# A change to a kernel

A Trainium2 kernel in raw Bass. Each change is traced through the code before it is run; then its result is given, and at the end why.

## The inputs

From the reference program:

~~~python
kernel_name = 'mk_adj_resnorm_d4_adj_512_6e130a'
~~~

The reference program's inputs, by name, type and shape:

~~~text
x: float32 [128, 64, 512]
adj: int32 [64, 64]
L0_gnn_W: float32 [512, 1024]
L0_gnn_b: float32 [512]
L1_gnn_W_heads: float32 [4, 512, 512]
L1_gnn_a_heads: float32 [4, 1024]
L1_gnn_W_out: float32 [2048, 512]
L1_gnn_a_out: float32 [1024]
L1_gnn_w1: float32 [512, 512]
L1_gnn_b1: float32 [512]
L1_gnn_w2: float32 [512, 512]
L1_gnn_b2: float32 [512]
L1_gnn_ln_gamma: float32 [512]
L1_gnn_ln_beta: float32 [512]
L2_gnn_W: float32 [512, 512]
L2_gnn_a_src: float32 [512]
L2_gnn_a_dst: float32 [512]
L3_gnn_W: float32 [512, 512]
L3_gnn_a_src: float32 [512]
L3_gnn_a_dst: float32 [512]
~~~

## The kernel

This version passes the check below. Parts that the changes do not touch are left out, as marked.

~~~python
from contextlib import ExitStack
import concourse.bass as bass
from concourse import mybir
F32 = mybir.dt.float32
F32R = mybir.dt.float32r
I32 = mybir.dt.int32
ALU = mybir.AluOpType
ACT = mybir.ActivationFunctionType
AX_X = mybir.AxisListType.X
P = 128
D = 512
KC = D // P
NODES = 64
# ... lines 14 to 19 left out
def ge(eng, sem, value):
    if not isinstance(value, int) or value > 0:
        eng.wait_ge(sem, value)
def capped(n, most):
    return min(n, most) if isinstance(n, int) else n
def split_passes(hi_lhs, lo_lhs, hi_rhs, lo_rhs):
    return ((hi_lhs, hi_rhs), (hi_lhs, lo_rhs), (lo_lhs, hi_rhs))
def product(nc, out, lhs, rhs, chunks, first=True, last=True):
    n = len(chunks)
    for c, (kl, kr) in enumerate(chunks):
        passes = split_passes(lhs[0][:, kl, :], lhs[1][:, kl, :], rhs[0][:, kr, :], rhs[1][:, kr, :])
# ... lines 31 to 53 left out
        self.turned = sb("turned", [P, heads, P])
# ... lines 55 to 57 left out
        self.summed, self.leaky, self.masked = sem("summed"), sem("leaky"), sem("masked")
        self.peaked, self.exp_ready, self.inverted = sem("peaked"), sem("exp_ready"), sem("inverted")
        self.prob_ready, self.turned_done, self.turned_ready = (
            sem("prob_ready"), sem("turned_done"), sem("turned_ready"))
    def pool_zero(self, nc):
        nc.gpsimd.memset(self.turned[:], 0.0).then_inc(self.zeroed, 1)
    def pool_diag(self, nc, pool, t, i64):
        pool.wait_ge(self.f_ready, self.f_parts * t + (self.f_parts + 1) // 2)
        ge(pool, self.scores_done, t)
        shape = [P, self.heads, NODES]
        nc.gpsimd.tensor_tensor(self.diag[:], i64[:, None, :].to_broadcast(shape),
                                self.f[:, 0:self.heads, None].to_broadcast(shape),
                                ALU.mult).then_inc(self.diag_ready, 1)
    def pe_scores(self, nc, pe, t, same_graph):
        pe.wait_ge(self.diag_ready, t + 1)
        ge(pe, self.summed, t)
        nc.tensor.matmul(self.scores_psum, same_graph[:], self.diag[:].rearrange("p h j -> p (h j)"),
                         start=True, stop=True).then_inc(self.scores_done, 1)
# ... lines 76 to 93 left out
    def act_exp(self, nc, act, t):
        ge(act, self.prob_ready, t)
        act.wait_ge(self.peaked, t + 1)
        ge(act, self.inverted, t)
        nc.scalar.activation(self.ex[:, 0, :], self.e2[:, 0, :], ACT.Exp, bias=self.peak[:],
                             accum_out=self.total[:]).then_inc(self.exp_ready, 1)
    def dve_after_exp(self, nc, dve, t):
        dve.wait_ge(self.exp_ready, t + 1)
        ge(dve, self.prob_ready, t)
        nc.vector.reciprocal(self.inv[:], self.total[:]).then_inc(self.inverted, 1)
# ... lines 104 to 111 left out
    def pe_turn(self, nc, pe, t, ident):
        pe.wait_ge(self.prob_ready, t + 1)
        ge(pe, self.turned_ready, 2 * t)
        for h in range(self.heads):
            ins = nc.tensor.transpose(self.turned_psum[:, h, :],
                                      self.prob[:, h, :, :].rearrange("p g j -> p (g j)"), ident[:])
        ins.then_inc(self.turned_done, 1)
# ... lines 119 to 125 left out
class HeadAttention:
    def __init__(self, nc, mem, ctx, name, kept, diag, ones, mask):
        def sb(n, shape, dt=F32):
            return mem.enter_context(nc.sbuf_tensor(f"{name}_{n}", shape, dt))
        def sem(n):
            return ctx.enter_context(nc.semaphore(f"{name}_{n}"))
# ... lines 132 to 141 left out
        self.turned = sb("turned", [P, 2, HEADS, NODES])
# ... lines 143 to 146 left out
        self.summed, self.leaky, self.masked = sem("summed"), sem("leaky"), sem("masked")
        self.peaked, self.shifted, self.exp_ready = sem("peaked"), sem("shifted"), sem("exp_ready")
        self.totalled, self.inverted, self.prob_ready = sem("totalled"), sem("inverted"), sem("prob_ready")
        self.turned_done, self.turned_ready = sem("turned_done"), sem("turned_ready")
    def pool_diag(self, nc, pool, t, p, j, i64):
# ... lines 152 to 161 left out
        nc.gpsimd.tensor_tensor(self.diag, i64[:, None, :].to_broadcast(shape),
                                self.f_halves[:, :, None].bitcast(F32).to_broadcast(shape),
                                ALU.mult).then_inc(self.diag_ready, 1)
    def pe_scores(self, nc, pe, t, same_graph):
        pe.wait_ge(self.diag_ready, t + 1)
        ge(pe, self.summed, t)
        for half in range(2):
            ins = nc.tensor.matmul(self.scores_psum, same_graph[:].bitcast(F32R),
                                   self.diag[:, half * HEADS:(half + 1) * HEADS, :].rearrange("p h j -> p (h j)"),
# ... lines 171 to 182 stand in the diff
        dve.wait_ge(self.leaky, t + 1)
        nc.vector.memset(self.pause[:], 0.0)
        nc.vector.copy_predicated(self.e1, self.mask[:, None, :].to_broadcast(self.shape),
                                  fill[:, 0:1, None].to_broadcast(self.shape)).then_inc(self.masked, 1)
# ... lines 187 to 191 left out
    def act_exp(self, nc, act, t):
        act.wait_ge(self.shifted, t + 1)
        ge(act, self.prob_ready, t)
        ge(act, self.totalled, t)
        nc.scalar.activation(self.ex, self.e1, ACT.Exp).then_inc(self.exp_ready, 1)
    def dve_after_exp(self, nc, dve, t):
        dve.wait_ge(self.exp_ready, t + 1)
        nc.vector.reduce_sum(self.total[:], self.ex, AX_X).then_inc(self.totalled, 1)
        dve.wait_ge(self.totalled, t + 1)
        ge(dve, self.prob_ready, t)
        nc.vector.reciprocal(self.inv[:], self.total[:]).then_inc(self.inverted, 1)
    def pool_prob(self, nc, pool, t):
        pool.wait_ge(self.inverted, t + 1)
        ge(pool, self.turned_done, t)
        for g in range(2):
            ins = nc.gpsimd.tensor_tensor(self.prob[:, :, g, :], self.ex,
                                          self.inv[:, :, None].to_broadcast(self.shape), ALU.mult)
        ins.then_inc(self.prob_ready, 1)
    def pe_turn(self, nc, pe, t, ident):
        pe.wait_ge(self.prob_ready, t + 1)
        ge(pe, self.turned_ready, 2 * t)
        for h in range(HEADS):
            ins = nc.tensor.transpose(self.turned_psum[:, h, :],
                                      self.prob[:, h, :, :].rearrange("p g j -> p (g j)"), ident[:])
        ins.then_inc(self.turned_done, 1)
# ... lines 217 to 222 left out
class Norm:
    def __init__(self, nc, ctx, name, shifted=False):
        def sb(n, shape):
            return ctx.enter_context(nc.sbuf_tensor(f"{name}_{n}", shape, F32))
        def sem(n):
            return ctx.enter_context(nc.semaphore(f"{name}_{n}"))
# ... lines 229 to 271 left out
        self.turned = piece(6 * NODES, P)
        self.f, self.peak, self.total, self.inv = cols[:, 0:2], cols[:, 8:9], cols[:, 16:17], cols[:, 24:25]
        self.zeroed, self.f_ready, self.diag_ready = sem("zeroed"), sem("f_ready"), sem("diag_ready")
        self.scores_done, self.summed, self.leaky = sem("scores_done"), sem("summed"), sem("leaky")
        self.peaked, self.exp_ready, self.inverted = sem("peaked"), sem("exp_ready"), sem("inverted")
        self.gated, self.prob_ready = sem("gated"), sem("prob_ready")
        self.turned_done, self.turned_ready = sem("turned_done"), sem("turned_ready")
    def pool_zero(self, nc):
        nc.gpsimd.memset(self.turned, 0.0).then_inc(self.zeroed, 1)
    def act_exp(self, nc, act, t):
        ge(act, self.prob_ready, t)
        act.wait_ge(self.peaked, t + 1)
        ge(act, self.inverted, t)
        nc.scalar.activation(self.ex[:, 0, :], self.e2[:, 0, :], ACT.Exp, bias=self.peak,
                             accum_out=self.total).then_inc(self.exp_ready, 1)
    def pe_turn(self, nc, pe, t, ident):
        pe.wait_ge(self.prob_ready, t + 1)
        ge(pe, self.turned_ready, 2 * t)
        nc.tensor.transpose(self.turned_psum[:, 0, :], self.prob[:, 0, :, :].rearrange("p g j -> p (g j)"),
                            ident[:]).then_inc(self.turned_done, 1)
# ... lines 292 to 331 left out
def gnn_stack_kernel(nc, x, x_turned, adj, W0T, b0, Wh, ah, Wo, ao, w1, b1, w2, b2, gamma, beta,
                     W2, a2s, a2d, W3, a3s, a3d, out):
    B, N, _ = x.shape
    T = B * N // P
# ... lines 336 to 346 left out
    with ExitStack() as top:
# ... lines 348 to 353 left out
        ident = sb("ident", [P, P])
# ... lines 355 to 357 left out
        same_graph = sb("same_graph", [P, P])
        i64 = sb("i64", [P, NODES])
        norm_consts = sb("norm_consts", [P, 3])
        fill1 = sb("fill1", [P, 1])
# ... lines 362 to 371 left out
        NV = 2 * HEADS
        TR = 2
        kept = w_first[:, TR:KC, :].rearrange("p a (b h n) -> p (a b) h n", b=2, h=HEADS)
        at = HeadAttention(nc, top, top, "ah", kept, diag_halves, ones, mask1)
# ... lines 376 to 378 left out
        big_hi = held.enter_context(nc.sbuf_tensor("big_hi", [P, NQ, D], F32R))
        big_lo = held.enter_context(nc.sbuf_tensor("big_lo", [P, NQ, D], F32R))
# ... lines 381 to 806 left out
        with ExitStack() as ctx:
            early = ExitStack()
            def sb(n, shape, dt=F32):
                return early.enter_context(nc.sbuf_tensor(n, shape, dt))
            def sem(n):
                return ctx.enter_context(nc.semaphore(n))
            def pb(n, shape):
                return ctx.enter_context(nc.psum_tensor(n, shape, F32))
            PAIRS = T // 2
            EARLY = 4
            TAIL = 5 * D + 2 * KC
            xa = [sb(f"xa{j}", [P, D]) for j in range(2)]
            xd = sb("xd", [P, D])
            yT = (sb("yT_hi", [P, 2, KC, 2 * P], F32R), sb("yT_lo", [P, 2, KC, 2 * P], F32R))
# ... lines 821 to 827 left out
            BLK = 32
            b2_col = sb("b2_col", [P, KC])
            ao_row = sb("ao_row", [P, 2, D])
            v_row = sb("v_row", [P, NV, D])
            terms = w_first[:, 0:TR, :]
# ... lines 833 to 840 stand in the diff
            at.turned_psum = shared[:].rearrange("p (h n) -> p h n", h=HEADS)
            ao_ = Attention(nc, early, ctx, "ao", 1, SLOPE_L1, smallp[:, SO:SO + NODES],
                            smallp[:, ST:ST + P].rearrange("p (h n) -> p h n", h=1), mask=mask1)
            a_loaded, v_row_loaded, terms_ready = sem("a_loaded"), sem("v_row_loaded"), sem("terms_ready")
            xa_loaded = [sem(f"xa_loaded{j}") for j in range(2)]
            xd_loaded = sem("xd_loaded")
            agg_done, y_hi_ready, y_lo_ready = sem("agg_done"), sem("y_hi_ready"), sem("y_lo_ready")
            h_done, ex_ready, neg_ready, hv_ready, hT_hi_ready, hT_lo_ready = (
                sem("h_done"), sem("ex_ready"), sem("neg_ready"), sem("hv_ready"), sem("hT_hi_ready"),
                sem("hT_lo_ready"))
            wo_done, who_ready, fo_part, uo_done, exo_ready, nego_ready, att_ready = (
                sem("wo_done"), sem("who_ready"), sem("fo_part"), sem("uo_done"), sem("exo_ready"),
                sem("nego_ready"), sem("att_ready"))
# ... lines 854 to 860 left out
            def late(n, shape, dt=F32):
                return ctx.enter_context(nc.sbuf_tensor(n, shape, dt))
# ... lines 863 to 926 left out
            def pair(p):
                return not isinstance(p, int) or 0 <= p < PAIRS
            def fresh(p):
                return not isinstance(p, int) or 0 < p < PAIRS
            def later(p):
                return not isinstance(p, int) or p > 0
            def by_head(bank):
                return bank.rearrange("p (h c n) -> p h c n", h=2, c=KC)
# ... lines 935 to 956 left out
            def _(sp):
# ... lines 958 to 970 left out
                def load_dots(t):
                    sp.wait_ge(terms_ready, NV * (t - EARLY))
                    sp.dma_start(xd[:], rows(x1_rows, t)).then_inc(xd_loaded, 16)
                def load_agg(p, j):
                    sp.wait_ge(agg_done, 4 * p + 3 + j)
                    sp.dma_start(xa[j][:], rows(x1_rows, 2 * p + 2 + j)).then_inc(xa_loaded[j], 16)
# ... lines 977 to 981 left out
                def store(s, j):
                    store_halves(s, j)
                    store_natural(s, j)
                def store_natural(s, j):
                    sp.wait_ge(nat_made, s + 1)
                    tile = rows(att_rows, s).rearrange("(g a) (c q b) -> q a c g b", a=BLK, q=P // BLK, b=BLK)
                    for q in range(P // BLK):
                        own = nat[j][q * BLK:(q + 1) * BLK, :].rearrange("p (c g b) -> p c g b", c=KC, b=BLK)
# ... lines 990 to 1011 stand in the diff
                        for j in range(2):
                            sp.dma_start(attS[b][part][:, :, j * P:(j + 1) * P].bitcast(F32),
# ... lines 1014 to 1019 left out
                def load_rows(g, k):
                    first = (HEADS + k - 2) * D
# ... lines 1022 to 1083 left out
            def _(pool):
                nc.gpsimd.sem_clear(layer0_sems)
                ao_.pool_zero(nc)
                def products_of(t, p, j, ks):
# ... lines 1088 to 1098 left out
                def split_att(s, j):
# ... lines 1100 to 1105 left out
                    nc.gpsimd.tensor_tensor(attT[:].rearrange("p (c n) -> p c n", c=KC),
                                            attT[:].rearrange("p (c n) -> p c n", c=KC),
                                            b2_col[:, :, None].to_broadcast([P, KC, P]), ALU.add
# ... lines 1109 to 1155 stand in the diff
                    if isinstance(t, int) and t == 0:
                        pool.wait_ge(g.v_loaded, 32)
                    pool.wait_ge(ready, t + 1)
# ... lines 1159 to 1212 left out
                pool.wait_ge(wo_done, 8 * PAIRS)
                run3(pool, step3)
            @block.scalar
            def _(act):
                def dots(t, p, j, ks):
                    for k in ks:
                        if k == 0:
                            ge(act, at.diag_ready, t - 1)
                        if k == HEADS:
                            ge(act, at.summed, t - 1)
# ... lines 1223 to 1235 stand in the diff
                    ge(act, hT_lo_ready, 2 * (k - 1) + half + 1)
                    nc.scalar.activation(ex[half][:], hp[half][:], ACT.Exp).then_inc(ex_ready, 1)
                def h_hi(k, half):
                    act.wait_ge(hv_ready, 2 * k + half + 1)
                    ge(act, wo_done, 2 * (k - 1) + half + 1)
                    nc.scalar.copy(hT[0][:, 2 * half:2 * half + 2, :].rearrange("p c n -> p (c n)"), ex[half][:]
                                   ).then_inc(hT_hi_ready, 1)
# ... lines 1243 to 1248 left out
                def out_exp(s):
                    act.wait_ge(uo_done, s + 1)
                    ge(act, nat_made, s)
                    nc.scalar.activation(attT[:], shared[:], ACT.Exp).then_inc(exo_ready, 1)
                def split_att(s, j, pairs_done):
                    act.wait_ge(att_ready, s + 1)
                    act.wait_ge(ao_.f_ready, 2 * pairs_done)
                    ge(act, att_hi_stored, 16 * s)
                    ge(act, att_stored, 4 * 16 * (s - j))
                    nc.scalar.copy(att_hi[:], attT[:]).then_inc(att_hi_made, 1)
# ... lines 1259 to 1379 stand in the diff
                    ge(act, g.sums_done, t)
                    nc.scalar.copy(g.aggS[0][:], g.agg[:]).then_inc(g.agg_hi_ready, 1)
                def turned3(g, t):
                    ge(act, g.agg_done, t)
                    g.att.act_turned(nc, act, t)
                def dot3(g, t, k):
                    ge(act, (g.att.diag_ready, g.att.summed)[k], t)
# ... lines 1387 to 1399 left out
                def h1_relu(i, r, bank=hp[1]):
                    first, _, _ = halves(i, r)
# ... lines 1402 to 1494 left out
                act.wait_ge(terms_ready, NV * (T - EARLY))
                ao_.act_turned(nc, act, 2 * m + 1)
                normalise3(n_1, 0, z1[:], x2[0][:], x2_ready)
                split_att(2 * m, 0, PAIRS)
                dot3(g2, 0, 0)
                weights_hi(2)
                dot3(g2, 0, 1)
# ... lines 1502 to 1513 stand in the diff
                    dve.wait_ge(ex_ready, 2 * k + half + 1)
                    nc.vector.tensor_scalar(ex[half][:], ex[half][:], 1.0, -1.0, ALU.min, ALU.add
                                            ).then_inc(neg_ready, 1)
                    dve.wait_ge(neg_ready, 2 * k + half + 1)
                    nc.vector.tensor_tensor(ex[half][:], hp[half][:], ex[half][:], ALU.max
                                            ).then_inc(hv_ready, 1)
                def h_lo(k, half):
                    dve.wait_ge(hT_hi_ready, 2 * k + half + 1)
                    own = slice(2 * half, 2 * half + 2)
                    nc.vector.tensor_tensor(hT[1][:, own, :].rearrange("p c n -> p (c n)"), ex[half][:],
                                            hT[0][:, own, :].bitcast(F32).rearrange("p c n -> p (c n)"),
                                            ALU.subtract).then_inc(hT_lo_ready, 1)
                def out_f(s, j, junk=junk, fresh_junk=False):
# ... lines 1527 to 1542 left out
                def out_elu(s):
# ... lines 1544 to 1547 left out
                    nc.vector.tensor_tensor(attT[:], shared[:], attT[:], ALU.max).then_inc(att_ready, 1)
# ... lines 1549 to 1556 left out
                def step(p):
                    m = p - 1
                    k = 4 * p
                    if pair(m):
                        h_lo(k - 1, 1)
                    if pair(p - 2):
# ... lines 1563 to 1633 stand in the diff
                    for c in range(KC):
                        dve.wait_ge(w_hi_parts, k * KC + c + 1)
# ... lines 1636 to 1638 left out
                def agg_lo(g, t):
                    dve.wait_ge(g.agg_hi_ready, t + 1)
                    nc.vector.tensor_tensor(g.aggS[1][:], g.agg[:], g.aggS[0][:].bitcast(F32), ALU.subtract
                                            ).then_inc(g.agg_lo_ready, 1)
                def scores(g, t):
# ... lines 1644 to 1646 left out
                    nc.vector.scalar_tensor_tensor(a.e1[:, 0, :], a.scores_psum, a.f[:, 1:2], bias23[:],
                                                   ALU.add, ALU.add).then_inc(a.summed, 1)
# ... lines 1649 to 1760 left out
                ao_.dve_after_exp(nc, dve, 2 * m + 1)
                dve.wait_ge(rows_loaded, 32)
                first_norm(0, 0)
                dve.wait_ge(terms_ready, NV * (T - EARLY))
# ... lines 1765 to 1767 left out
                first_norm(1, 1)
                weights_lo(2)
# ... lines 1770 to 1801 stand in the diff
                    for j in range(2):
                        if h == 0 and c == 0:
                            ge(pe, who_ready, 2 * (m - 1) + j + 1)
                        own = slice(j * P, (j + 1) * P)
                        w = (HEADS + h) * KC + c
                        passes = split_passes(hT[0][:, c, own], hT[1][:, c, own], big_hi[:, w, :], big_lo[:, w, :])
                        for i, (a, b) in enumerate(passes):
                            ins = nc.tensor.matmul(wop[j][:], a, b, start=h == 0 and c == 0 and i == 0,
                                                   stop=h == HEADS - 1 and c == KC - 1 and i == 2)
                    if c % 2 == 1:
                        ins.then_inc(wo_done, 1)
                def out_sums(s, j):
                    pe.wait_ge(ao_.turned_ready, 2 * s + 2)
                    for c in range(KC):
                        ins = nc.tensor.matmul(shared[:, c * P:(c + 1) * P], who[j][:, c * P:(c + 1) * P],
                                               ao_.turned[:, 0, :], start=True, stop=True)
# ... lines 1818 to 1895 stand in the diff
                    ge(pe, g.agg_lo_ready, t)
                    for c in range(KC):
                        ins = nc.tensor.matmul(g.agg[:, c, :], x[:, c * P:(c + 1) * P], g.att.turned[:, 0, :],
                                               start=True, stop=True)
                    ins.then_inc(g.agg_done, 1)
                def project3(g, t, part):
                    if part == 0:
                        pe.wait_ge(g.agg_lo_ready, t + 1)
                        ge(pe, g.z_ready, t)
                        if isinstance(t, int) and t == 0:
                            pe.wait_ge(w_lo_parts, g.q + KC)
                            pe.wait_ge(who_ready, 2 * PAIRS)
                    ins = product(nc, g.sums[:], g.aggS, (w_hi, w_lo),
                                  [(c, g.q + c) for c in range(2 * part, 2 * part + 2)],
                                  first=part == 0, last=part == 1)
                    if part == 1:
                        ins.then_inc(g.sums_done, 1)
# ... lines 1913 to 1917 left out
                def first_half(i, r, bank=hp[1]):
                    first, _, b = halves(i, r)
# ... lines 1920 to 2043 left out
~~~

## The check

Each version is built for the chip and then run in the instruction-level simulator with its race detector on. The run must end, and the outputs must be finite and agree with the reference within bounds. A version can fail by a data race, a semaphore race, a deadlock, NaN or inf, wrong values, a read of memory that it has not written, or a refusal by the build. The simulator fills memory that was never written with NaN and refuses most reads of bytes that still belong to an earlier tile.

## Change 1, to the kernel above

~~~diff
--- before.py
+++ after.py
@@ -171,12 +171,16 @@
                                    start=half == 0, stop=half == 1)
         ins.then_inc(self.scores_done, 1)
     def dve_before_exp(self, nc, dve, t, p, j, fill):
+        self.dve_add(nc, dve, t, p, j)
+        self.dve_peak(nc, dve, t, fill)
+    def dve_add(self, nc, dve, t, p, j):
         dve.wait_ge(self.scores_done, t + 1)
         dve.wait_ge(self.f_ready[j], 8 * p + 2 * HEADS)
         ge(dve, self.exp_ready, t)
         nc.vector.tensor_tensor(self.e1, self.scores_psum.rearrange("p (h j) -> p h j", h=HEADS),
                                 self.f[:, j, HEADS:, None].to_broadcast(self.shape), ALU.add
                                 ).then_inc(self.summed, 1)
+    def dve_peak(self, nc, dve, t, fill):
         dve.wait_ge(self.summed, t + 1)
         nc.vector.scalar_tensor_tensor(self.e1, self.e1, SLOPE_L1, self.e1, ALU.mult, ALU.max
                                        ).then_inc(self.leaky, 1)
@@ -833,8 +837,10 @@
             agg = pb("agg", [P, 2, D])
             hp = [pb(f"hp{b}", [P, D]) for b in range(2)]
             wop = [pb(f"wop{j}", [P, D]) for j in range(2)]
-            smallp = pb("smallp", [P, D])
-            shared = pb("shared", [P, D])
+            agg_b = pb("agg_b", [P, 2, D])
+            shared, smallp = agg_b[:, 0, :], agg_b[:, 1, :]
+            banks = (agg, agg_b)
+            EVICTED = ((0, 0), (1, 0), (0, 1), (1, 1))
             SO, SH, ST = NODES, P, 3 * P
             at.prob = sb("ah_prob", [P, HEADS, 2, NODES])
             at.scores_psum = smallp[:, SH:SH + HEADS * NODES]
@@ -990,22 +996,21 @@
                         sp.dma_start(tile[q], own
                                      ).then_inc(att_stored, 16)
                 def step(p):
+                    if fresh(p + 2) and later(p):
+                        load_dots(2 * p + 4)
                     if pair(p - 2):
+                        store_natural(2 * p - 4, 0)
                         store(2 * p - 3, 1)
                     for j in range(2):
                         if pair(p) and pair(p + 1):
                             load_agg(p, j)
-                    if fresh(p + 2) and later(p):
-                        load_dots(2 * p + 4)
+                    if fresh(p + 2):
+                        load_dots(2 * p + 5)
                     if isinstance(p, int) and p == PAIRS - 1:
                         sp.wait_ge(at.prob_ready, T)
                         sp.dma_start(w_first[:], chunked(w1)).then_inc(w_first_loaded, 16)
                     if pair(p - 1):
                         store_halves(2 * p - 2, 0)
-                    if fresh(p + 2):
-                        load_dots(2 * p + 5)
-                    if pair(p - 1) and not (isinstance(p, int) and p == PAIRS - 1):
-                        store_natural(2 * p - 2, 0)
                 run(sp, step, first=0)
                 def load_split(t, b):
                     for part, source in ((0, att_hi_rows), (1, att_lo_rows)):
@@ -1109,47 +1114,44 @@
                                             ).then_inc(att_b2_made, 1)
                 def step(p):
                     m = p - 1
-                    if pair(p + 1):
-                        if later(p):
-                            products_of(2 * p + 3, p + 1, 1, range(2, 4))
-                        at.pool_prob(nc, pool, 2 * p + 2)
-                        if later(p):
-                            products_of(2 * p + 3, p + 1, 1, range(4, 5))
+                    first = 2 * p + 4, p + 2, 0
+                    second = 2 * p + 5, p + 2, 1
+                    if pair(p + 1):
+                        at.pool_diag(nc, pool, 2 * p + 3, p + 1, 1, i64)
+                    if fresh(p + 2):
+                        products_of(*first, range(0, 1))
                     if pair(p - 2):
                         split_att(2 * (p - 2) + 1, 1)
-                    if pair(p + 1):
-                        if later(p):
-                            products_of(2 * p + 3, p + 1, 1, range(5, 6))
-                        at.pool_diag(nc, pool, 2 * p + 3, p + 1, 1, i64)
-                        if later(p):
-                            products_of(2 * p + 3, p + 1, 1, range(6, 7))
+                    if fresh(p + 2):
+                        products_of(*first, range(1, 2))
+                    if pair(p + 1):
+                        at.pool_prob(nc, pool, 2 * p + 2)
+                    if fresh(p + 2):
+                        products_of(*first, range(2, 4))
                     if pair(m):
                         ao_.pool_diag(nc, pool, 2 * m, i64)
-                    if pair(p + 1):
-                        if later(p):
-                            products_of(2 * p + 3, p + 1, 1, range(7, NV))
-                    if fresh(p + 2):
-                        products_of(2 * p + 4, p + 2, 0, range(0, 2))
+                    if fresh(p + 2):
+                        products_of(*first, range(4, 6))
                     if pair(m):
                         ao_.pool_prob(nc, pool, 2 * m)
-                    if pair(p + 1):
-                        at.pool_prob(nc, pool, 2 * p + 3)
-                    if fresh(p + 2):
-                        products_of(2 * p + 4, p + 2, 0, range(2, 3))
-                    if pair(m):
-                        ao_.pool_diag(nc, pool, 2 * m + 1, i64)
-                    if fresh(p + 2):
-                        products_of(2 * p + 4, p + 2, 0, range(3, 6))
+                    if fresh(p + 2):
+                        products_of(*first, range(6, NV))
                     if pair(p + 2):
                         at.pool_diag(nc, pool, 2 * p + 4, p + 2, 0, i64)
                     if pair(m):
+                        ao_.pool_diag(nc, pool, 2 * m + 1, i64)
+                    if pair(p + 1):
+                        at.pool_prob(nc, pool, 2 * p + 3)
+                    if fresh(p + 2):
+                        products_of(*second, range(0, 2))
+                    if pair(m):
                         ao_.pool_prob(nc, pool, 2 * m + 1)
                     if fresh(p + 2):
-                        products_of(2 * p + 4, p + 2, 0, range(6, NV))
+                        products_of(*second, range(2, 5))
                     if pair(m):
                         split_att(2 * m, 0)
-                    if pair(p + 2):
-                        products_of(2 * p + 5, p + 2, 1, range(0, 2))
+                    if fresh(p + 2):
+                        products_of(*second, range(5, NV))
                 at.pool_diag(nc, pool, 2, 1, 0, i64)
                 run(pool, step, first=0)
                 def products3(g, t, k, x, ready):
@@ -1223,13 +1225,15 @@
                         act.wait_ge(terms_ready, NV * (t - EARLY) + k + 1)
                         nc.scalar.activation(terms[:, k % TR, :], terms[:, k % TR, :], ACT.Identity,
                                              accum_out=at.f[:, j, k:k + 1]).then_inc(at.f_ready[j], 1)
-                def y_hi(p, q, j, side):
+                def y_hi(p, q, n):
+                    j, side = EVICTED[n]
                     act.wait_ge(agg_done, 4 * p + 2 * q + j + 1)
                     ge(act, h_done, 2 * (4 * p + 2 * q + side - 1))
-                    ge(act, y_lo_ready, 2 * (4 * p + 2 * q + j) + side)
+                    if n > 1:
+                        act.wait_ge(y_lo_ready, 4 * (2 * p + q) + n - 1)
                     own = slice(j * P, (j + 1) * P)
                     nc.scalar.copy(yT[0][:, side, :, own].rearrange("p c (g n) -> p g c n", g=2),
-                                   agg[:].rearrange("p g (h c n) -> p h g c n", h=2, c=KC)[:, side]
+                                   banks[j][:].rearrange("p g (h c n) -> p h g c n", h=2, c=KC)[:, side]
                                    ).then_inc(y_hi_ready, 1)
                 def exp(k, half):
                     act.wait_ge(h_done, 2 * k + half + 1)
@@ -1259,121 +1263,89 @@
                 def step(p):
                     m = p - 1
                     k = 4 * p
-                    d1 = 2 * p + 3, p + 1, 1
-                    d0 = 2 * p + 4, p + 2, 0
+                    first = 2 * p + 4, p + 2, 0
+                    second = 2 * p + 5, p + 2, 1
                     if pair(m):
                         h_hi(k - 1, 1)
                     if pair(p - 2):
                         out_exp(2 * (p - 2) + 1)
-                    if pair(p + 1):
-                        if later(p):
-                            dots(*d1, (0,))
-                    if pair(p):
-                        exp(k, 0)
+                    exp(k, 0)
                     if pair(p + 1):
                         at.act_exp(nc, act, 2 * p + 2)
-                        if later(p):
-                            dots(*d1, (1,))
-                    if pair(p):
-                        exp(k, 1)
-                    if pair(p + 1):
-                        if later(p):
-                            dots(*d1, (2,))
+                    if fresh(p + 2):
+                        dots(*first, (0,))
                     if pair(p - 2):
                         split_att(2 * (p - 2) + 1, 1, p - 1)
-                    if pair(p):
-                        h_hi(k, 0)
-                        y_hi(p, 1, 0, 0)
-                    if pair(p + 1):
-                        if later(p):
-                            dots(*d1, (3,))
+                    exp(k, 1)
+                    h_hi(k, 0)
+                    if fresh(p + 2):
+                        dots(*first, (1, 2))
                     if pair(m):
                         keep_wo(m, 0)
-                    if pair(p):
-                        h_hi(k, 1)
+                    h_hi(k, 1)
                     if pair(m):
                         keep_wo(m, 1)
-                    if pair(p + 1):
-                        if later(p):
-                            dots(*d1, (4,))
-                    if pair(p):
-                        exp(k + 1, 0)
-                    if pair(p + 1):
-                        if later(p):
-                            dots(*d1, (5,))
-                    if pair(p):
-                        y_hi(p, 1, 0, 1)
+                    if fresh(p + 2):
+                        dots(*first, (3,))
+                    exp(k + 1, 0)
+                    if fresh(p + 2):
+                        dots(*first, (4,))
+                    if pair(m):
+                        ao_.act_exp(nc, act, 2 * m)
+                    exp(k + 1, 1)
+                    for n in range(3):
+                        y_hi(p, 1, n)
+                    if pair(p + 1):
+                        at.act_exp(nc, act, 2 * p + 3)
+                    y_hi(p, 1, 3)
+                    h_hi(k + 1, 0)
+                    if fresh(p + 2):
+                        dots(*first, (5, 6))
+                    h_hi(k + 1, 1)
                     if pair(p + 1):
                         at.act_turned(nc, act, 2 * p + 2, p + 1, 0, agg_done)
-                    if pair(p):
-                        exp(k + 1, 1)
-                    if pair(p + 1):
-                        if later(p):
-                            dots(*d1, (6,))
-                    if pair(p):
-                        y_hi(p, 1, 1, 0)
-                        h_hi(k + 1, 0)
-                        y_hi(p, 1, 1, 1)
-                    if pair(p + 1):
-                        if later(p):
-                            dots(*d1, (7,))
-                    if pair(p):
-                        h_hi(k + 1, 1)
-                    if pair(m):
-                        ao_.act_exp(nc, act, 2 * m)
-                    if fresh(p + 2):
-                        dots(*d0, (0,))
-                    if pair(p):
-                        exp(k + 2, 0)
-                    if pair(p + 1):
-                        at.act_exp(nc, act, 2 * p + 3)
-                    if fresh(p + 2):
-                        dots(*d0, (1,))
-                    if pair(p):
-                        exp(k + 2, 1)
                     if pair(m):
                         ao_.act_turned(nc, act, 2 * m)
                     if fresh(p + 2):
-                        dots(*d0, (2,))
+                        dots(*first, (7,))
+                    exp(k + 2, 0)
+                    if pair(m):
+                        ao_.act_exp(nc, act, 2 * m + 1)
+                    if fresh(p + 2):
+                        dots(*second, (0,))
+                    exp(k + 2, 1)
+                    if pair(m):
+                        out_exp(2 * m)
+                    if fresh(p + 2):
+                        dots(*second, (1,))
+                    h_hi(k + 2, 0)
+                    if pair(m):
+                        split_att(2 * m, 0, m + 1)
+                    if fresh(p + 2):
+                        dots(*second, (2, 3))
+                    h_hi(k + 2, 1)
                     if pair(p + 1):
                         at.act_turned(nc, act, 2 * p + 3, p + 1, 1, agg_done)
-                    if pair(p):
-                        h_hi(k + 2, 0)
-                    if fresh(p + 2):
-                        dots(*d0, (3,))
-                    if pair(p):
-                        h_hi(k + 2, 1)
-                    if pair(m):
-                        out_exp(2 * m)
-                        ao_.act_exp(nc, act, 2 * m + 1)
-                    if pair(p + 1):
-                        y_hi(p + 1, 0, 0, 0)
-                    if fresh(p + 2):
-                        dots(*d0, (4,))
-                    if pair(p):
-                        exp(k + 3, 0)
-                    if fresh(p + 2):
-                        dots(*d0, (5,))
-                    if pair(p + 1):
-                        y_hi(p + 1, 0, 0, 1)
-                    if pair(p):
-                        exp(k + 3, 1)
                     if pair(m):
                         ao_.act_turned(nc, act, 2 * m + 1)
-                        split_att(2 * m, 0, m + 1)
-                    if fresh(p + 2):
-                        dots(*d0, (6,))
-                    if pair(p + 1):
-                        y_hi(p + 1, 0, 1, 0)
-                    if pair(p):
-                        h_hi(k + 3, 0)
-                    if pair(p + 1):
-                        y_hi(p + 1, 0, 1, 1)
-                    if fresh(p + 2):
-                        dots(*d0, (7,))
-                for j in range(2):
-                    for side in range(2):
-                        y_hi(0, 0, j, side)
+                    if fresh(p + 2):
+                        dots(*second, (4,))
+                    exp(k + 3, 0)
+                    if fresh(p + 2):
+                        dots(*second, (5,))
+                    exp(k + 3, 1)
+                    if pair(p + 1):
+                        for n in range(3):
+                            y_hi(p + 1, 0, n)
+                    if fresh(p + 2):
+                        dots(*second, (6,))
+                    if pair(p + 1):
+                        y_hi(p + 1, 0, 3)
+                    h_hi(k + 3, 0)
+                    if fresh(p + 2):
+                        dots(*second, (7,))
+                for n in range(4):
+                    y_hi(0, 0, n)
                 run(act, step, first=0)
                 def agg_hi3(g, t):
                     act.wait_ge(g.agg_done, t + 1)
@@ -1502,12 +1474,13 @@
                 run3(act, step3)
             @block.vector
             def _(dve):
-                def y_lo(p, q, j, side):
-                    dve.wait_ge(y_hi_ready, 2 * (4 * p + 2 * q + j) + side + 1)
+                def y_lo(p, q, n):
+                    j, side = EVICTED[n]
+                    dve.wait_ge(y_hi_ready, 4 * (2 * p + q) + n + 1)
                     own = slice(j * P, (j + 1) * P)
                     nc.vector.tensor_tensor(
                         yT[1][:, side, :, own].rearrange("p c (g n) -> p g c n", g=2),
-                        agg[:].rearrange("p g (h c n) -> p h g c n", h=2, c=KC)[:, side],
+                        banks[j][:].rearrange("p g (h c n) -> p h g c n", h=2, c=KC)[:, side],
                         yT[0][:, side, :, own].bitcast(F32).rearrange("p c (g n) -> p g c n", g=2),
                         ALU.subtract).then_inc(y_lo_ready, 1)
                 def elu(k, half):
@@ -1563,71 +1536,56 @@
                         natural(2 * (p - 2), 0)
                     if pair(p + 1):
                         at.dve_before_exp(nc, dve, 2 * p + 2, p + 1, 0, fill1)
-                    if pair(p):
-                        elu(k, 0)
                     if pair(p - 2):
                         out_elu(2 * (p - 2) + 1)
+                    elu(k, 0)
                     if pair(p + 1):
                         at.dve_after_exp(nc, dve, 2 * p + 2)
-                    if pair(p):
-                        elu(k, 1)
-                    if pair(p):
-                        h_lo(k, 0)
-                    if pair(p):
-                        y_lo(p, 1, 0, 0)
-                        h_lo(k, 1)
+                    elu(k, 1)
+                    h_lo(k, 0)
+                    if pair(p + 1):
+                        at.dve_add(nc, dve, 2 * p + 3, p + 1, 1)
                     if pair(m):
                         out_f(2 * m, 0)
                     if pair(p - 2):
                         natural(2 * (p - 2) + 1, 1)
-                    if pair(p):
-                        elu(k + 1, 0)
-                        y_lo(p, 1, 0, 1)
-                        elu(k + 1, 1)
-                        y_lo(p, 1, 1, 0)
+                    h_lo(k, 1)
                     if pair(m):
                         ao_.dve_before_exp(nc, dve, 2 * m, fill1)
-                    if pair(p):
-                        h_lo(k + 1, 0)
-                        y_lo(p, 1, 1, 1)
-                        h_lo(k + 1, 1)
+                    elu(k + 1, 0)
+                    if pair(p + 1):
+                        at.dve_peak(nc, dve, 2 * p + 3, fill1)
                     if pair(m):
                         ao_.dve_after_exp(nc, dve, 2 * m)
-                    if pair(p + 1):
-                        at.dve_before_exp(nc, dve, 2 * p + 3, p + 1, 1, fill1)
-                    if pair(p):
-                        elu(k + 2, 0)
+                    elu(k + 1, 1)
+                    for n in range(3):
+                        y_lo(p, 1, n)
+                    h_lo(k + 1, 0)
+                    y_lo(p, 1, 3)
+                    if pair(m):
+                        out_f(2 * m + 1, 1)
                     if pair(p + 1):
                         at.dve_after_exp(nc, dve, 2 * p + 3)
-                    if pair(m):
-                        out_f(2 * m + 1, 1)
-                    if pair(p):
-                        elu(k + 2, 1)
-                        h_lo(k + 2, 0)
+                    h_lo(k + 1, 1)
+                    elu(k + 2, 0)
                     if pair(m):
                         ao_.dve_before_exp(nc, dve, 2 * m + 1, fill1)
-                    if pair(p):
-                        h_lo(k + 2, 1)
-                    if pair(m):
+                    elu(k + 2, 1)
+                    if pair(m):
+                        ao_.dve_after_exp(nc, dve, 2 * m + 1)
                         out_elu(2 * m)
-                        ao_.dve_after_exp(nc, dve, 2 * m + 1)
-                    if pair(p + 1):
-                        y_lo(p + 1, 0, 0, 0)
-                    if pair(p):
-                        elu(k + 3, 0)
-                    if pair(p + 1):
-                        y_lo(p + 1, 0, 0, 1)
-                    if pair(p):
-                        elu(k + 3, 1)
-                    if pair(p + 1):
-                        y_lo(p + 1, 0, 1, 0)
-                    if pair(p):
-                        h_lo(k + 3, 0)
-                    if pair(p + 1):
-                        y_lo(p + 1, 0, 1, 1)
-                for j in range(2):
-                    for side in range(2):
-                        y_lo(0, 0, j, side)
+                    h_lo(k + 2, 0)
+                    h_lo(k + 2, 1)
+                    elu(k + 3, 0)
+                    elu(k + 3, 1)
+                    if pair(p + 1):
+                        for n in range(3):
+                            y_lo(p + 1, 0, n)
+                    h_lo(k + 3, 0)
+                    if pair(p + 1):
+                        y_lo(p + 1, 0, 3)
+                for n in range(4):
+                    y_lo(0, 0, n)
                 dve.wait_ge(a_loaded, 16)
                 run(dve, step, first=0)
                 def weights_lo(k):
@@ -1770,32 +1728,38 @@
                 run3(dve, step3)
             @block.tensor
             def _(pe):
-                def aggregate(p, q, j):
-                    pe.wait_ge(at.turned_ready, 2 * (2 * p + j + 1))
-                    pe.wait_ge(xa_loaded[j], 16 * p + 16)
-                    ge(pe, y_lo_ready, 2 * (4 * p + 2 * q + j))
-                    for c in range(KC):
-                        for g in range(2):
-                            own = slice(g * NODES, (g + 1) * NODES)
-                            ins = nc.tensor.matmul(by_head(agg[:, g, :])[:, :, c, :],
-                                                   xa[j][own, c * P:(c + 1) * P],
-                                                   at.turned[own, j, 2 * q:2 * q + 2, :], start=True, stop=True)
-                    ins.then_inc(agg_done, 1)
-                def project(p, h):
+                def aggregate(p, q, before):
+                    a = 2 * p + q
+                    for j in range(2):
+                        pe.wait_ge(at.turned_ready, 2 * (2 * p + j + 1))
+                        pe.wait_ge(xa_loaded[j], 16 * p + 16)
+                        ge(pe, y_lo_ready, 4 * a - 1 + j)
+                        if j == 1:
+                            before()
+                        for c in range(KC):
+                            for g in range(2):
+                                own = slice(g * NODES, (g + 1) * NODES)
+                                ins = nc.tensor.matmul(by_head(banks[j][:, g, :])[:, :, c, :],
+                                                       xa[j][own, c * P:(c + 1) * P],
+                                                       at.turned[own, j, 2 * q:2 * q + 2, :], start=True, stop=True)
+                        ins.then_inc(agg_done, 1)
+                def banks_free(p, q):
+                    pe.wait_ge(y_lo_ready, 4 * (2 * p + q) + 4)
+                def project(p, h, half):
                     k = 4 * p + h
                     side = h % 2
-                    pe.wait_ge(y_lo_ready, 2 * (4 * p + 2 * (h // 2) + 1) + side + 1)
-                    for half in range(2):
-                        ge(pe, hv_ready, 2 * (k - 1) + half + 1)
-                        for s in range(2):
-                            f = slice((2 * half + s) * P, (2 * half + s + 1) * P)
-                            for c in range(KC):
-                                passes = split_passes(big_hi[:, h * KC + c, f], big_lo[:, h * KC + c, f],
-                                                      yT[0][:, side, c, :], yT[1][:, side, c, :])
-                                for i, (a, b) in enumerate(passes):
-                                    ins = nc.tensor.matmul(hp[half][:, s * 2 * P:(s + 1) * 2 * P], a, b,
-                                                           start=c == 0 and i == 0, stop=c == KC - 1 and i == 2)
-                        ins.then_inc(h_done, 1)
+                    if half == 0:
+                        pe.wait_ge(y_lo_ready, 4 * (2 * p + h // 2) + 2 + 2 * side)
+                    ge(pe, hv_ready, 2 * (k - 1) + half + 1)
+                    for s in range(2):
+                        f = slice((2 * half + s) * P, (2 * half + s + 1) * P)
+                        for c in range(KC):
+                            passes = split_passes(big_hi[:, h * KC + c, f], big_lo[:, h * KC + c, f],
+                                                  yT[0][:, side, c, :], yT[1][:, side, c, :])
+                            for i, (a, b) in enumerate(passes):
+                                ins = nc.tensor.matmul(hp[half][:, s * 2 * P:(s + 1) * 2 * P], a, b,
+                                                       start=c == 0 and i == 0, stop=c == KC - 1 and i == 2)
+                    ins.then_inc(h_done, 1)
                 def out_part(m, h, c):
                     k = 4 * m + h
                     pe.wait_ge(hT_lo_ready, 2 * k + c // 2 + 1)
@@ -1818,78 +1782,67 @@
                     ins.then_inc(uo_done, 1)
                 def step(p):
                     m = p - 1
-                    if pair(p):
-                        project(p, 0)
-                    if pair(m):
-                        out_part(m, 3, 0)
-                        out_part(m, 3, 1)
-                    if pair(p):
-                        aggregate(p, 1, 0)
-                    if pair(m):
-                        out_part(m, 3, 2)
-                        out_part(m, 3, 3)
-                    if pair(p):
-                        project(p, 1)
-                    if pair(p + 1):
-                        ge(pe, att_ready, 2 * (p - 2) + 2)
+                    def scores_read():
+                        pe.wait_ge(at.summed, capped(2 * p + 4, T))
+                        if pair(m):
+                            ge(pe, att_ready, 2 * (p - 2) + 2)
+                            pe.wait_ge(ao_.summed, 2 * m + 1)
+                    def turned_read():
+                        if pair(m):
+                            pe.wait_ge(ao_.turned_ready, 2 * (2 * m + 2))
+                    project(p, 0, 0)
+                    project(p, 0, 1)
+                    if pair(m):
+                        for c in range(KC):
+                            out_part(m, 3, c)
+                    if pair(p + 1):
+                        at.pe_scores(nc, pe, 2 * p + 3, same_graph)
+                    project(p, 1, 0)
+                    if pair(m):
+                        pe.wait_ge(at.summed, capped(2 * p + 4, T))
+                        ao_.pe_scores(nc, pe, 2 * m, same_graph)
+                    project(p, 1, 1)
+                    aggregate(p, 1, scores_read)
+                    for c in range(KC):
+                        out_part(p, 0, c)
+                    banks_free(p, 1)
+                    if pair(p + 1):
                         at.pe_turn(nc, pe, 2 * p + 2, ident)
-                    if pair(p):
-                        out_part(p, 0, 0)
-                        out_part(p, 0, 1)
-                    if pair(m):
-                        ge(pe, at.summed, capped(2 * p + 3, T))
-                        ao_.pe_scores(nc, pe, 2 * m, same_graph)
-                    if pair(p):
-                        aggregate(p, 1, 1)
-                        out_part(p, 0, 2)
-                        out_part(p, 0, 3)
-                    if pair(p + 1):
-                        ge(pe, ao_.summed, 2 * m + 1)
-                        at.pe_scores(nc, pe, 2 * p + 3, same_graph)
-                    if pair(p):
-                        project(p, 2)
-                    if pair(m):
-                        pe.wait_ge(at.summed, capped(2 * p + 4, T))
+                    if pair(m):
                         ao_.pe_turn(nc, pe, 2 * m, ident)
-                    if pair(p):
-                        out_part(p, 1, 0)
-                        out_part(p, 1, 1)
-                    if pair(p + 1):
-                        at.pe_turn(nc, pe, 2 * p + 3, ident)
-                    if pair(p):
-                        out_part(p, 1, 2)
+                    project(p, 2, 0)
                     if pair(m):
                         pe.wait_ge(ao_.turned_ready, 2 * (2 * m + 1))
                         ao_.pe_scores(nc, pe, 2 * m + 1, same_graph)
-                    if pair(p):
-                        out_part(p, 1, 3)
-                    if pair(m):
-                        pe.wait_ge(at.turned_ready, capped(2 * (2 * p + 4), 2 * T))
+                    project(p, 2, 1)
+                    if pair(m):
+                        pe.wait_ge(at.turned_ready, capped(2 * (2 * p + 3), 2 * T))
                         out_sums(2 * m, 0)
-                    if pair(p + 1):
-                        aggregate(p + 1, 0, 0)
-                    if pair(p):
-                        project(p, 3)
+                    for c in range(KC):
+                        out_part(p, 1, c)
                     if pair(m):
                         pe.wait_ge(ao_.summed, 2 * m + 2)
                         ao_.pe_turn(nc, pe, 2 * m + 1, ident)
-                    if pair(p):
-                        out_part(p, 2, 0)
-                        out_part(p, 2, 1)
-                    if pair(p + 1):
-                        aggregate(p + 1, 0, 1)
-                    if pair(p):
-                        out_part(p, 2, 2)
-                        out_part(p, 2, 3)
-                    if pair(m):
                         pe.wait_ge(att_ready, 2 * m + 1)
+                    if pair(p + 1):
+                        at.pe_turn(nc, pe, 2 * p + 3, ident)
+                    project(p, 3, 0)
+                    project(p, 3, 1)
+                    if pair(p + 1):
+                        aggregate(p + 1, 0, turned_read)
+                    for c in range(KC):
+                        out_part(p, 2, c)
+                    if pair(p + 1):
+                        banks_free(p + 1, 0)
+                    if pair(m):
                         out_sums(2 * m + 1, 1)
                     if pair(p + 2):
-                        ge(pe, ao_.turned_ready, 2 * (2 * m + 2))
                         at.pe_scores(nc, pe, 2 * p + 4, same_graph)
-                aggregate(0, 0, 0)
+                def nothing_before():
+                    pass
+                aggregate(0, 0, nothing_before)
+                banks_free(0, 0)
                 at.pe_scores(nc, pe, 2, same_graph)
-                aggregate(0, 0, 1)
                 run(pe, step, first=0)
                 def aggregate3(g, t, x):
                     pe.wait_ge(g.att.turned_ready, 2 * t + 2)
~~~

### Trace

1. The hunks in order.
   - HeadAttention: `dve_before_exp` splits into `dve_add` and `dve_peak`.
   - PSUM: `smallp` and `shared` become halves of a two-bank `agg_b`. `banks = (agg, agg_b)` and `EVICTED` are new.
   - SP: `load_dots` and `store_natural` are reordered.
   - Pool: the order of products, diag, prob and split_att changes.
   - ACT: `y_hi` is indexed by n, and the step is reordered.
   - DVE: `y_lo` is indexed by n, and the step is reordered.
   - PE: `aggregate` fills both banks, `banks_free` is new, `project` goes by half, and the step is reordered.

2. PSUM space. `agg` is [P,2,512] fp32, two banks. `hp` takes 2, `wop` 2 and `agg_b` 2, which makes 8, the same as before. `shared` is now an AP. `shared[:]`, `shared[:].rearrange`, `shared[:, c*P:(c+1)*P]` and `smallp[:, SH:...]` all index an AP, and the model slices APs the same way. `agg_b[:, 0, :]` is [P,512]. This closes.

3. The y counts. For a = 2p+q, `aggregate` increments agg_done once per j, giving 2a+j+1. `y_hi` waits on `4 * p + 2 * q + j + 1`, the same value. EVICTED order is n0 (j0,s0), n1 (j1,s0), n2 (j0,s1), n3 (j1,s1). The `y_lo` wait is 4a+n+1 of y_hi_ready. Side 0 is complete at y_lo_ready 4a+2 and side 1 at 4a+4; `project` waits `+ 2 + 2 * side`. Bank 0 is fully evicted after n=2, count 4a+3. For the next aggregate a+1, `4 * a - 1 + j` gives 4(a+1)-1 = 4a+3 for j=0 and 4a+4 for j=1. At a=0 these are -1 and 0, and `ge` skips them.

4. `y_hi` for n>1 waits y_lo_ready ≥ 4a+n-1: n=2 needs 4a+1 (y_lo n0, bank 0), n=3 needs 4a+2 (y_lo n1, bank 1). That keeps ACT off a bank DVE reads. With n=0 and n=1 there is no such wait. At n=1 ACT reads bank 1 while DVE reads bank 0, which is disjoint. At n=0 the agg_done wait implies the old eviction. `y_lo` n=0 reads bank 0 while ACT n=1 reads bank 1. `y_lo` n=1 waits hi n=1, and ACT n=2 on bank 0 waits lo n=0. `y_lo` n=2 waits hi n=2, and ACT n=3 is on bank 1 after lo n=1. The counts are exact.

5. yT overwrite. `y_hi` waits h_done ≥ 2(4p+2q+side-1). For p, q=1, side 0 that is 2(4p+1), the end of project(p,0). For side 1 it is 2(4p+2), the end of project(p,1). `y_lo` follows `y_hi`.

6. Does PE order deadlock? PE runs project(p,0), out_part(m,3), at.pe_scores(2p+3), project(p,1,0), ao_.pe_scores(2m), project(p,1,1), aggregate(p,1), out_part(p,0), banks_free, pe_turn. project(p,1,1) waits hv_ready 2(k)+2, which is elu(k,1), so exp(k,1) and h_done 2k+2 suffice. project(p,1,0) waits elu(k,0).
   Start at p=0. DVE runs before_exp(2), which needs scores 2 (issued before run), then elu(0,0), after_exp(2), elu(0,1), h_lo(0,0) and dve_add(3). dve_add needs scores_done 4, hence PE pe_scores(3), which waits diag_ready 4 and summed ≥ 3. Pool issues diag(3) first. Summed 3 came from the DVE add of t=2.

7. pool_diag writes `diag` after scores_done t, and diag(3) needs scores 2. `prob` for t=2 then waits inverted 3. Pool diag(2p+4) waits scores 2p+3, and prob(2p+3) comes after it. prob(2p+3) waits turned_done 2p+3, meaning pe_turn(2p+2). That turn is issued after `banks_free(p,1)`, which needs y_lo(p,1,3).

8. The e1, ex and total chain at DVE. dve_add(2p+3) waits exp_ready 2p+3, and act_exp(2p+2) is issued after exp(k,0). dve_add writes `e1`, whose last reader is act_exp(2p+2). `act_exp(2p+3)` waits `prob_ready` 2p+3 (pool_prob(2p+2)) and shifted 2p+4. dve_peak runs before elu(k+1,1), and ACT issues act_exp(2p+3) after y_hi n=2.

9. Does the ACT order block the DVE? ACT issues exp(k+1,1), y_hi(p,1,0..2), at.act_exp(2p+3), y_hi 3. DVE issues elu(k+1,1), y_lo 0..2, h_lo(k+1,0), y_lo 3. h_lo(k+1,0) needs ACT h_hi(k+1,0), which stands after `y_hi(p, 1, 3)`. y_hi 3 needs only y_lo n=1, already passed. at.act_exp(2p+3) needs pool_prob(2p+2), which needs inverted by after_exp(2p+2), earlier. No cycle here.

10. The second group: ACT y_hi(p+1,0,0..2), dots, y_hi 3, h_hi(k+3,0); DVE elu(k+3,1), y_lo 0..2, h_lo(k+3,0), y_lo 3. The aggregate needs turned(2p+2) and turned(2p+3), all issued before by ACT. PE issues pe_turn(2p+3) before project(p,3).
    DVE h_lo(k+3,1) is in the next step, and ACT h_hi(k-1,1) opens the next step. PE out_part(p,2,c) waits hT_lo_ready 2(k+2)+2, the h_lo(k+2,1) before. PE project(p,3,1) waits hv_ready 2(k+2)+2.

11. PE out_part(p,0) precedes banks_free(p,1). project(p,1,1) precedes aggregate(p,1). DVE y_lo(p,1,·) follows elu(k+1,1), which needs project(p,1,1), so it is met. Before that DVE needs ao_.dve_before_exp(2m), scores from PE ao_.pe_scores(2m). That waits `at.summed` ≥ min(2p+4,T), from dve_add(2p+3), which is placed before elu(k+1,0). dve_add does not need project(p,1). It comes after h_lo(k,0), which needs ACT h_hi(k,0), which needs hv_ready 2k+1. out_f(2m,0) follows dve_add and precedes h_lo(k,1).
    Is ao_.pe_scores(2m) ahead of its diag? Pool ao_.pool_diag(2m) waits f_ready from out_f(2m,0). Before it on Pool stand split_att(2m-1), at.pool_prob(2p+2) and products(first, 0..3).
    ACT before y_hi: ao_.act_exp(2m) waits peaked, from DVE before elu(k+1,0). ACT exp(k+1,0) comes before it and needs project(p,1,0). PE issues project(p,1,0) before ao_.pe_scores. Its wait is hv_ready, elu(k,0).

12. Products on Pool need terms freed by ACT dots. With TR=2, product k waits for dot k-2. Pool products(first, 2..3) need dots(first, 0, 1). ACT dots (0), (1,2) stand before keep_wo(m,0), and products 4 and 5 need dots 2 and 3. Pool ao_.prob(2m) follows products 4 and 5. ACT dot 3 stands before exp(k+1,0), so it does not depend on ao_.exp. Pool products 6,7 need dots 4 (before ao_.act_exp) and 5, which is placed after h_hi(k+1,0). Pool at.pool_diag(2p+4), ao_.pool_diag(2m+1) and at.pool_prob(2p+3) come later.
    ACT dot(first,0) waits `at.diag_ready` ≥ t-1 = 2p+3 for t=2p+4. f[j=0] slots for diag(2p+2) are then safe. For k==HEADS, summed ≥ 2p+3. For `second` t=2p+5, k==0: diag_ready ≥ 2p+4 (diag 2p+3), met; summed ≥ 2p+4, dve_add(2p+3), met.
    at.pool_diag(2p+4) needs f parts k 0..HEADS-1 only partly; printed dots for `first` finish with (7) before exp(k+2,0). A wait on f_ready up to 4 parts is satisfied by dots 0..3. If it waited for parts beyond, `first` still finishes before any ACT need of that diag. ACT dots(5,6) need product 6 from Pool, preceded by ao_.pool_prob(2m), needing inverted from ao_.dve_after_exp(2m), earlier than y. Dot 7 follows act_turned(2p+2) and ao_.act_turned(2m). These need pe_turn, needing prob 2m, issued before product 6. No cycle.

13. p = 0, where `later(p)` was required: the products for t=4,5. Old order: t=4 products at p=0 (fresh(2)), t=5's (0,1) at p=0 and its rest at p=1. Now all of t=5 runs at p=0. xd loads: `load_dots(2p+5)` is issued at every fresh(p+2), and `load_dots(2p+4)` only under `later(p)`, so t=4 is loaded before. load_dots(5) waits terms_ready ≥ 8 and Pool produces 8 with t=4. Good. load_dots(2p+4) at p=1, t=6, waits 16. SP order at p=0: load_agg(0,0) waits agg_done 3, load_agg(0,1) waits 4, then load_dots(5).

14. load_agg's threshold `4 * p + 3 + j`: agg_done is 4p+1, 4p+2 for q=0 and 4p+3 (j0), 4p+4 (j1) for q=1. Good.
    Now SP at step p: load_dots(2p+4) waits terms 16p, complete at Pool's step p-1. store_natural(2p-4,0) and store(2p-3,1) precede load_agg(p,·), whose data feed aggregate(p+1,0).
    natural(2(p-2),0) is at the DVE step's top. natural(2p-3,1) at DVE comes after out_f(2m,0), early. ACT split_att(2p-3) waits att_hi_stored 16(2p-3), so store_halves(2p-4), issued in SP step p-1. `att_stored, 4*16*(s-j)` with s=2p-3, j=1 needs 64(2p-4), the natural stores of tiles 0..2p-5, done in step p-1. For split_att(2m,0), s=2p-2: 64(2p-2) needs tiles through 2p-3, both stored in SP step p. att_hi_stored 16(2p-2) needs store_halves(2p-3), step p. These are met without SP waiting on later work: SP's wait is nat_made 2p-2, from DVE natural(2p-3,1). That natural's wait and nat reuse lie in left-out lines.

15. Bank conflicts of agg_b. `aggregate` j=1 writes both halves, g=0 shared and g=1 smallp. At aggregate(p,1), `scores_read` requires at.summed 2p+4, att_ready 2p-2 and ao_.summed 2m+1. Shared's other users are the transposes `at.turned_psum` and out_sums; ao_'s turned is in smallp. At aggregate(p+1,0): shared users are turn 2p+3, with the turned_ready wait 2(2(p+1)+1+1) = 4p+8, and out_sums(2m), whose att_ready wait is before that. smallp users are ao_ scores(2m+1), with ao_.summed 2m+2 waited, and ao_ turn 2m+1, with turned_read 2(2m+2). All closed. After banks_free every y read is done.

16. But smallp is one bank with SO, SH and ST regions. PE at.pe_scores(2p+3) occurs after banks_free(p,0) of the prior step. at.pe_scores(2p+3) is also preceded by at.pe_scores(2p+2), with `ge(pe, self.summed, t)` closing it. ao_.pe_scores(2m) waits at.summed 2p+4. ao_.pe_turn(2m) follows scores_read. ao_.pe_scores(2m+1) waits turned 2(2m+1). ao_.pe_turn(2m+1) waits summed 2m+2. at.pe_scores(2p+4) follows turned_read, which is done when pair(p+1). pair(p+2) implies pair(p+1), so it is covered.

17. The shared bank. at.pe_turn(2p+2) follows banks_free. The out_sums(2m) wait `capped(2 * (2 * p + 3), 2 * T)` is turned 2p+2 read. at.pe_turn(2p+3) sits after `att_ready, 2 * m + 1`, so shared is read. out_sums(2m+1) follows aggregate(p+1,0) and banks_free, so turn 2p+3 is read.
    In the tail, p=PAIRS: pair(p+1) is false, turned_read is skipped, and att_ready 2m+1 is waited under pair(m).

18. Unconditional calls. `exp(k, 0)`, `project(p,...)` and `aggregate(p, 1, ...)` lost `if pair(p)`. If `run` goes to p=PAIRS (m=PAIRS-1) or beyond, project(PAIRS) would run on y that never comes: y_lo_ready 4(2·PAIRS)+2 exceeds the final 8·PAIRS. `run` is left out, and `run(..., first=0)` in the passing code guarded pair(p), `pair(m)` and `pair(p-2)`, while SP's step tests `p == PAIRS - 1`. The epilogue prints `ao_.dve_after_exp(nc, dve, 2 * m + 1)`, `ao_.act_turned(nc, act, 2 * m + 1)`, `split_att(2 * m, 0, PAIRS)` and `normalise3` with an m of its own. So the last pair's out stages are written by hand after the run, and `wo_done, 8 * PAIRS` is waited by Pool ahead of run3. The steps therefore end at p=PAIRS-1, where pair(p) always holds. The removed guards were redundant.

19. The tail seam. At the run's end the epilogue with m=PAIRS-1 touches shared, smallp and `h_lo(k-1,1)`. The last step leaves the same out_part(p,2) done and out_part(p,3) owed, as before. At p=PAIRS-1 out_sums(2m+1,1) is last, as before. In the old code ao_.pe_turn(2m+1) had the same place, and its turned read is awaited by out_sums. The f_ready wait in split_att(…, p-1) is `ao_.f_ready, 2*pairs_done`: split_att(2m,0,m+1) needs f_ready 2m+2, from out_f(2m+1), issued before. Good.

20. ACT out_exp(2m) needs uo_done 2m+1, from PE out_sums(2m), after project(p,2,1), which needs elu(k+1,1). ACT then issues h_hi(k+2,0). PE's att_ready 2m+1 needs DVE out_elu(2m), issued after elu(k+2,1) and ao_.after_exp(2m+1), before h_lo(k+2,0). ACT ao_.act_exp(2m+1) waits inverted and prob_ready 2m+1. DVE ao_.before_exp(2m+1) needs ao_ scores(2m+1), before project(p,2,1). Its diag is Pool's ao_.pool_diag(2m+1), after products(6,7) of `first`, at.pool_diag(2p+4). Product 7 needs dot 5 and the diag needs scores 2p+3. Good. pe_scores(2m+1) precedes project(p,2,1), and of the project halves ACT exp(k+2,0) needs only project(p,2,0).
    Pool's at.pool_prob(2p+3) waits turned_done 2p+3, issued. PE pe_turn(2p+3) needs it, along with inverted 2p+4, from DVE at.after_exp(2p+3) before h_lo(k+1,1). Good.

21. Pool split_att(2m,0) comes after `second` products 0..4, where product 4 needs dot 2. ACT dots(second, 2,3) follow ACT split_att(2m,0), which waits att_ready, att_hi_stored and att_stored, none owed by Pool's later work. DVE out_elu(2m) waits nothing of Pool's later work.

22. Weighed: PE, ACT, DVE and Pool orders show no cycle, and every rewrite of `agg_b` has its read awaited. The riskiest access is the j=1 aggregate over shared and smallp, closed by `scores_read` and `turned_read`. What remains is in left-out lines. The forecast is a pass.

Verdict before the run: it passes the check (chance of passing: 77 in 100).

### Result

The version passed the check.

## Why change 1 passed

A near version failed with a data race:

~~~text
PsumBankConflict: PSUM bank conflict (core 0): Activation READ(agg) and the earlier DVE READ(agg) both use PSUM bank 0, partitions 0-31, and nothing orders them: the earlier instruction is DVE instruction #590 and engine Activation is only synchronized with DVE instructions through #589.
Prior Instruction I-7103 : DVE TensorTensor wait:S[y_hi_ready]>=1 out=[dt.float32r@yT_lo_set:[[2048, 128], [64, 2], [256, 4], [1, 64]]] in=[dt.float32@agg_set:[[1024, 128], [512, 2], [1, 256]], dt.float32@yT_hi_set:[[2048, 128], [64, 2], [256, 4], [1, 64]]] op=AluOpType.subtract  update:S[y_lo_ready]++1
[cut]
~~~

From that version to this one:

~~~diff
--- before.py
+++ after.py
@@ -841,5 +841,5 @@
             shared, smallp = agg_b[:, 0, :], agg_b[:, 1, :]
             banks = (agg, agg_b)
-            EVICTED = ((0, 0), (1, 0), (1, 1), (0, 1))
+            EVICTED = ((0, 0), (1, 0), (0, 1), (1, 1))
             SO, SH, ST = NODES, P, 3 * P
             at.prob = sb("ah_prob", [P, HEADS, 2, NODES])
@@ -1230,4 +1230,6 @@
                     act.wait_ge(agg_done, 4 * p + 2 * q + j + 1)
                     ge(act, h_done, 2 * (4 * p + 2 * q + side - 1))
+                    if n > 1:
+                        act.wait_ge(y_lo_ready, 4 * (2 * p + q) + n - 1)
                     own = slice(j * P, (j + 1) * P)
                     nc.scalar.copy(yT[0][:, side, :, own].rearrange("p c (g n) -> p g c n", g=2),
@@ -1732,5 +1734,5 @@
                         pe.wait_ge(at.turned_ready, 2 * (2 * p + j + 1))
                         pe.wait_ge(xa_loaded[j], 16 * p + 16)
-                        ge(pe, y_lo_ready, 4 * a - j)
+                        ge(pe, y_lo_ready, 4 * a - 1 + j)
                         if j == 1:
                             before()
@@ -1743,5 +1745,5 @@
                         ins.then_inc(agg_done, 1)
                 def banks_free(p, q):
-                    pe.wait_ge(y_lo_ready, 4 * (2 * p + q) + 3)
+                    pe.wait_ge(y_lo_ready, 4 * (2 * p + q) + 4)
                 def project(p, h, half):
                     k = 4 * p + h
~~~

The place most easily broken is the eviction, where ACT and DVE both read `agg` and `agg_b`. The two `y_hi` calls with n 0 and 1 read different banks. n=2 returns to bank `agg` and n=3 to `agg_b`. `if n > 1: act.wait_ge(y_lo_ready, 4 * (2 * p + q) + n - 1)` holds n=2 until `y_lo` n=0 is done, and n=3 until n=1 is done.

The near version has no such wait and the order `((0, 0), (1, 0), (1, 1), (0, 1))`. Its message names the DVE subtract with `y_hi_ready>=1`, which is `y_lo(0, 0, 0)` reading `agg`, against an Activation read of `agg`. ACT was synchronised only through DVE #589, and the read is #590. The ACT side is likely `y_hi` n=3, which there is the pair (0, 1). Its n=2 had the same gap on `agg_b` (not run).

The deciding rule stands in the message and in the Trainium skill's PSUM page: two engines in one bank and quadrant collide, read against read included.

The reorder also moves each bank's last eviction: `agg` at 4a+3, `agg_b` at 4a+4. Hence `4 * a - 1 + j` and `banks_free` at +4. The near counts `4 * a - j` and +3 fitted its own order.

On a chip. No chip run of this version is shown, and a pass in the simulator leaves that open.

The trace in hindsight. Step 4 decided it: it found the wait that keeps ACT off a bank DVE is reading. Steps 3, 15 and 16 recount correctly for reuse of both banks.

Step 17 is false in "In the tail, p=PAIRS: pair(p+1) is false": the last trip is p=PAIRS-1, where `pair(p+1)` is already false, as step 18 has it.

Step 19 is false in "in the old code ao_.pe_turn(2m+1) had the same place": it stood after `project(p, 3)`, and now stands before `project(p, 3, 0)`.

Step 18 inferred the range of the left-out `run`. The pass supports it, since `project(PAIRS, 0, 0)` would wait for 8·PAIRS+2 against a final 8·PAIRS. Steps 7 and 14 lean on left-out lines for diag and `nat` reuse. The pass settles these for the simulator only.

To carry over. When an eviction by two engines is reordered over several PSUM banks, list each bank's reads by both engines in issue order and check that a wait separates every cross-engine pair, read against read included. Then recount the bank-free thresholds from the new last read of each bank.
